# A change to a kernel

A Trainium2 kernel in Tile for eight cores. Each change is traced through the code before it is run; then its result is given, and at the end why.

## The inputs

From the reference program:

~~~python
kernel_name = 'mk_vit_tower_d1_tok_img1024_r4_a5115e'
~~~

The reference program's inputs, by name, type and shape, before any split over the cores:

~~~text
x: bfloat16 [64, 3, 96, 96]
L0_tok_W: bfloat16 [256, 768]
L0_tok_b: bfloat16 [256]
L0_attn_wq: bfloat16 [256, 256]
L0_attn_bq: bfloat16 [256]
L0_attn_wk: bfloat16 [256, 256]
L0_attn_bk: bfloat16 [256]
L0_attn_wv: bfloat16 [256, 256]
L0_attn_bv: bfloat16 [256]
L0_attn_wo: bfloat16 [256, 256]
L0_attn_bo: bfloat16 [256]
L0_attn_gamma: bfloat16 [256]
L0_attn_beta: bfloat16 [256]
L0_ffn_gate_w: bfloat16 [256, 8]
L0_ffn_w1: bfloat16 [8, 256, 1024]
L0_ffn_w2: bfloat16 [8, 1024, 256]
~~~

## The kernel

This version passes the check below.

~~~python
import numpy as np
import ml_dtypes
import concourse.bass as bass
import concourse.tile as tile
from concourse import mybir
from concourse.libnrt import ArmIdentity
from concourse.replica_groups import get_dma_mask_from_physical
ACT = mybir.ActivationFunctionType
ALU = mybir.AluOpType
AX = mybir.AxisListType
BF = mybir.dt.bfloat16
F16 = mybir.dt.float16
F32 = mybir.dt.float32
def input_shard_spec():
    return {"x": (("core_a", "core_b", "hbm"), None, None, None)}
def _consts():
    eye = np.eye(128, dtype=np.float32)
    nsel = np.zeros((128, 128), np.float32)
    kmask = np.zeros((128, 1), np.float32)
    pmask = np.zeros((128, 2), np.float32)
    for p in range(128):
        pmask[p, 1 - (p // 16) % 2] = -1e30
    dmask = np.zeros((128, 288), np.float32)
    for b in range(2):
        nsel[64 * b:64 * b + 36, 64 * b:64 * b + 64] = -1.0
        kmask[64 * b + 36:64 * b + 64] = -1e30
        dmask[64 * b:64 * b + 36] = np.repeat(np.eye(36), 8, axis=1)
    esel = np.zeros((128, 64), np.float32)
    for p in range(4):
        for d in range(16):
            esel[32 * p + 16 + d, 16 * p + d] = 1.0
    iota = np.broadcast_to(np.arange(1, 19, dtype=np.float32), (72, 18))
    dm = np.zeros((72, 2, 72), np.float32)
    for t in range(72):
        dm[t, t // 36, t] = 1.0
    om = np.zeros((1, 2, 72), np.float32)
    om[0, 0, 36:] = -1.0
    om[0, 1, :36] = -1.0
    off = np.zeros((64, 1), np.float32)
    off[32:] = 9.0
    rsum = np.zeros((64, 32), np.float32)
    for i in range(2):
        rsum[32 * i:32 * i + 32] = np.eye(32)
    return eye, nsel, kmask, pmask, dmask, esel, iota, dm.reshape(72, 144), om.reshape(1, 144), off, rsum
def kernel(tc, ins, outs):
    nc = tc.nc
    out = outs[0]
    x = ins["x"]
    eye, nsel_n, kmask_n, pmask_n, dmask_n, esel_n, iota_n, dm_n, om_n, off_n, rsum_n = _consts()
    bfn, hn = ml_dtypes.bfloat16, np.float16
    V, A, G, T = nc.vector, nc.scalar, nc.gpsimd, nc.tensor
    with (
        tc.tile_pool(name="sb", bufs=1) as sb,
        tc.tile_pool(name="wk", bufs=4) as wk,
    ):
        pool = []
        def newpool(name):
            if pool:
                endpool()
            cm = tc.tile_pool(name=name, bufs=1, space=bass.MemoryType.PSUM)
            pool.append(cm)
            pool.append(cm.__enter__())
            pool.reverse()
        def endpool():
            pool.pop().__exit__(None, None, None)
            pool.pop()
        def pO(shape, dt=F32, name="po"):
            return pool[0].tile(shape, dt, name=name, tag="O", bufs=7)
        def pP(shape, dt=F32, name="pp"):
            return pool[0].tile(shape, dt, name=name, tag="P", bufs=4)
        def pA(shape, dt=F32, name="pa"):
            return pool[0].tile(shape, dt, name=name, tag="A", bufs=3)
        def pB(shape, dt=F32, name="pb"):
            return pool[0].tile(shape, dt, name=name, tag="B", bufs=2)
        def const(arr, dt, name):
            t = sb.tile(list(arr.shape), dt, name=name)
            d = nc.inline_tensor(np.ascontiguousarray(arr), name="c_" + name)
            return t, d
        newpool("ps1")
        def load(arr, dt, name, eng):
            t, d = const(arr, dt, name)
            eng.dma_start(out=t[:], in_=d[:])
            return t
        A.add_instruction(mybir.InstLoadActFuncSet(name=nc.get_next_instruction_name(), act_func_set_id=6, ins=[], outs=[]))
        xp = sb.tile([96, 3, 768], BF, name="xp")
        Wsb = sb.tile([128, 2, 768], BF, name="Wsb")
        Wv = ins["L0_tok_W"].rearrange("(k p) f -> p k f", p=128)
        xv = [x[:, c].rearrange("b (g y) w -> b g (y w)", y=8) for c in range(3)]
        nc.sync.dma_start(out=xp[:, 0], in_=xv[0])
        nc.scalar.dma_start(out=xp[:, 1], in_=xv[1])
        idb = load(eye.astype(bfn), BF, "idb", nc.sync)
        nc.scalar.dma_start(out=xp[:, 2], in_=xv[2])
        nc.sync.dma_start(out=Wsb[:, :, 0:384], in_=Wv[:, :, 0:384])
        nc.scalar.dma_start(out=Wsb[:, :, 384:768], in_=Wv[:, :, 384:768])
        btok = sb.tile([1, 256], BF, name="btok")
        nc.sync.dma_start(out=btok[:], in_=ins["L0_tok_b"][:].unsqueeze(0))
        brow = sb.tile([36, 4, 32], BF, name="brow")
        V.memset(brow[:], 0.0)
        for s, o16, nm in ((0, 0, "bq"), (1, 0, "bk"), (1, 16, "bv")):
            nc.sync.dma_start(out=brow[32 * s:32 * s + 4, :, o16:o16 + 16], in_=ins["L0_attn_" + nm].rearrange("(g j d) -> g j d", g=4, j=4))
        wqr = sb.tile([128, 2, 256], BF, name="wqr")
        wkr = sb.tile([128, 2, 256], BF, name="wkr")
        wvr = sb.tile([128, 2, 256], BF, name="wvr")
        nc.sync.dma_start(out=wkr[:], in_=ins["L0_attn_wk"].rearrange("(k p) n -> p k n", p=128))
        nc.sync.dma_start(out=wvr[:], in_=ins["L0_attn_wv"].rearrange("(k p) n -> p k n", p=128))
        nc.sync.dma_start(out=wqr[:], in_=ins["L0_attn_wq"].rearrange("(k p) n -> p k n", p=128))
        rep = {}
        for nm in ("bo", "gamma", "beta"):
            rep[nm] = sb.tile([72, 256], BF, name="rep_" + nm)
            nc.sync.dma_start(out=rep[nm][:], in_=ins["L0_attn_" + nm][:].partition_broadcast(72))
        esel = load(esel_n.astype(hn), F16, "esel", nc.sync)
        nsel = load(nsel_n.astype(bfn), BF, "nsel", nc.sync)
        pmask = load(pmask_n, F32, "pmask", nc.sync)
        kmask = load(kmask_n, F32, "kmask", nc.sync)
        dmask = load(dmask_n.astype(bfn), BF, "dmask", nc.sync)
        wor = sb.tile([128, 8, 256], BF, name="wor")
        for p in range(4):
            nc.sync.dma_start(out=wor[32 * p:32 * p + 32], in_=ins["L0_attn_wo"].rearrange("(j r) n -> r j n", r=32))
        gw = sb.tile([128, 2, 8], BF, name="gw")
        nc.sync.dma_start(out=gw[:], in_=ins["L0_ffn_gate_w"].rearrange("(k p) n -> p k n", p=128))
        dm = load(dm_n, F32, "dm", nc.sync)
        om = load(om_n, F32, "om", nc.sync)
        iota = load(iota_n.astype(np.float32), F32, "iota", nc.sync)
        off = load(off_n, F32, "off", nc.sync)
        rsum = load(rsum_n.astype(hn), F16, "rsum", nc.sync)
        w1 = sb.tile([128, 8, 2, 1024], BF, name="w1")
        w2 = sb.tile([128, 8, 8, 256], BF, name="w2")
        for e in range(8):
            nc.sync.dma_start(out=w1[:, e], in_=ins["L0_ffn_w1"][e].rearrange("(k p) h -> p k h", p=128))
        for e in range(8):
            nc.sync.dma_start(out=w2[:, e], in_=ins["L0_ffn_w2"][e].rearrange("(k p) c -> p k c", p=128))
        wm = sb.tile([128, 512], BF, name="wm")
        V.memset(wm[:], 0.0)
        wz = [sb.tile([128, 128], BF, name=f"wz{i}") for i in range(2)]
        for i in range(2):
            G.memset(wz[i][:], 0.0)
        ones = sb.tile([1, 72], BF, name="ones")
        V.memset(ones[:], 1.0)
        onef = sb.tile([1, 32], F32, name="onef")
        V.memset(onef[:], 1.0)
        eps = sb.tile([72, 1], F32, name="eps")
        V.memset(eps[:], 1e-5)
        QC = sb.tile([128, 1184], F16, name="QC")
        KC = sb.tile([128, 1184], F16, name="KC")
        V.memset(QC[:, 1152:1184], 0.0)
        V.memset(KC[:, 1152:1184], 0.0)
        V2 = sb.tile([128, 16, 4, 2, 16], F16, name="V2")
        ones2 = sb.tile([128, 32], F16, name="ones2")
        V.memset(ones2[:], 1.0)
        mx = [sb.tile([128, 4, 8], BF, name=f"mx{i}") for i in range(2)]
        R = [sb.tile([128, 4, 36, 8], BF, name=f"R{i}") for i in range(2)]
        m9 = sb.tile([64, 16], F32, name="m9")
        G.memset(m9[:], -5.0)
        idh = sb.tile([128, 128], F16, name="idh")
        G.tensor_copy(out=idh[:], in_=idb[:])
        wq = sb.tile([128, 2, 16, 32], BF, name="wq")
        G.memset(wq[:, :, :, 16:32], 0.0)
        wkv = sb.tile([128, 2, 16, 32], BF, name="wkv")
        for k in range(2):
            G.tensor_copy(out=wkv[:, k, :, 0:16], in_=wkr[:, k].rearrange("p (j d) -> p j d", d=16))
            G.tensor_copy(out=wkv[:, k, :, 16:32], in_=wvr[:, k].rearrange("p (j d) -> p j d", d=16))
            G.tensor_copy(out=wq[:, k, :, 0:16], in_=wqr[:, k].rearrange("p (j d) -> p j d", d=16))
        Sel = sb.tile([72, 4, 8, 32], F16, name="Sel")
        SelA = sb.tile([72, 3, 8, 64], F16, name="SelA")
        SelB = sb.tile([72, 8, 32], F16, name="SelB")
        hT = [sb.tile([128, 8 * 72 + 16], BF, name=f"hT{e}") for e in range(8)]
        wps = pool[0].tile([128, 512], F32, name="wps", tag="W", bufs=1)
        def warm(n, t=wps, w=512, l=wm):
            for _ in range(n):
                T.matmul(t[:, 0:w], lhsT=l[:, 0:128], rhs=wm[:, 0:w], start=True, stop=True)
        warm(4)
        xT = sb.tile([128, 6, 288], BF, name="xT")
        xr = sb.tile([96, 3, 6, 128], BF, name="xr")
        WT = sb.tile([128, 6, 256], BF, name="WT")
        def xtr(c):
            V.tensor_copy(out=xr[:, c].rearrange("q g (y w) -> q y g w", w=16), in_=xp[:, c].rearrange("q (y g w) -> q y g w", g=6, w=16))
            t = pO([128, 6, 96], BF, name="xtp")
            for g in range(6):
                T.transpose(out=t[:, g, :], in_=xr[:, c, g, :], identity=idb[0:96, 0:96])
            (V.tensor_copy if c == 2 else A.copy)(xT[:, c * 2:c * 2 + 2, :].rearrange("p y (b g) -> p g b y", g=6), t[:].rearrange("p g (b y) -> p g b y", y=2))
        def wtr(half):
            t = pO([128, 3, 256], BF, name="wtp")
            for f in range(3):
                for k in range(2):
                    T.transpose(out=t[:, f, k * 128:(k + 1) * 128],
                                in_=Wsb[:, k, (half * 3 + f) * 128:(half * 3 + f + 1) * 128], identity=idb[:])
            (V.tensor_copy if half == 0 else A.copy)(WT[:, half * 3:half * 3 + 3, :], t[:])
        xtr(0)
        xtr(1)
        xtr(2)
        wtr(0)
        wtr(1)
        xn = sb.tile([72, 4, 256], F16, name="xn")
        xnb = sb.tile([72, 4, 256], F16, name="xnb")
        hs = sb.tile([72, 4, 256], F32, name="hs")
        hb = sb.tile([72, 4, 256], F32, name="hb")
        def stats(src, name):
            st = wk.tile([72, 6], F32, name="st", tag="st")
            V.bn_stats(out=st[:], in_=src)
            mv = wk.tile([72, 2], F32, name="mv", tag="mv")
            V.bn_aggr(out=mv[:], in_=st[:])
            lv = wk.tile([72, 1], F32, name="lv", tag="lv")
            A.activation(lv[:], mv[:, 1:2], ACT.Ln, bias=eps[:])
            rs = wk.tile([72, 1], F32, name="rs", tag="rs")
            A.activation(rs[:], lv[:], ACT.Exp, scale=-0.5)
            return mv, rs
        xnT = sb.tile([128, 2, 288], F16, name="xnT")
        hps = []
        def embed(p):
            hp = pO([72, 256], name="hp")
            o = hp[:]
            T.matmul(o, lhsT=ones[:], rhs=btok[:], start=True, stop=False)
            for f in range(6):
                T.matmul(o, lhsT=xT[:, f, p * 72:p * 72 + 72], rhs=WT[:, f, :], start=False, stop=(f == 5))
            mv, rs = stats(o, "1")
            V.tensor_scalar(out=xn[:, p], in0=o, scalar1=mv[:, 0:1], scalar2=rs[:], op0=ALU.subtract, op1=ALU.mult)
            A.copy(hs[:, p], o)
            G.tensor_tensor(out=xnb[:, p], in0=xn[:, p], in1=rep["bo"][:], op=ALU.add)
            G.tensor_tensor(out=hb[:, p], in0=hs[:, p], in1=rep["beta"][:], op=ALU.add)
        xtt = {}
        def xntr(p):
            if p % 2 == 0:
                xtt[0] = pO([128, 2, 2, 72], F16, name="xntp")
            t = xtt[0][:, p % 2]
            for k in range(2):
                T.transpose(out=t[:, k], in_=xn[:, p, k * 128:(k + 1) * 128], identity=idh[0:72, 0:72])
            (V.tensor_copy if p < 2 else A.copy)(xnT[:, :, p * 72:p * 72 + 72], t)
        embed(0)
        embed(1)
        embed(2)
        embed(3)
        G.memset(Sel[:], 0.0)
        G.memset(SelA[:], 0.0)
        G.memset(SelB[:], 0.0)
        for e in range(8):
            G.memset(hT[e][:, 576:592], 0.0)
        bcol = sb.tile([128, 2, 4], F32, name="bcol")
        bt = pO([128, 36], BF, name="bt")
        T.transpose(out=bt[:], in_=brow[:].rearrange("g j r -> g (j r)"), identity=idb[0:36, 0:36])
        V.tensor_copy(out=bcol[:, 0], in_=bt[:, 0:4])
        V.tensor_copy(out=bcol[:, 1], in_=bt[:, 32:36])
        for p in range(4):
            xntr(p)
            warm(2 if p < 3 else 0)
        QK1 = [sb.tile([128, 4, 288], F16, name=f"QK1_{s}") for s in range(2)]
        for g in range(4):
            for s, w in ((0, wq), (1, wkv)):
                t = pO([128, 288], name="qk1")
                for k in range(2):
                    T.matmul(t[:], lhsT=w[:, k, 4 * g:4 * g + 4, :].rearrange("f j r -> f (j r)"), rhs=xnT[:, k, :],
                             start=(k == 0), stop=(k == 1))
                if s == 0:
                    V.tensor_scalar(out=QK1[s][:, g, :], in0=t[:], scalar1=bcol[:, s, g:g + 1], scalar2=None, op0=ALU.add)
                else:
                    A.activation(QK1[s][:, g, :], t[:], ACT.Identity, bias=bcol[:, s, g:g + 1])
        for jj in range(4):
            for s, dst in ((0, QC), (1, KC)):
                t = pO([128, 4, 72], name="qk2")
                for p in range(4):
                    T.matmul(t[32 * p:32 * p + 32], lhsT=idh[:, 32 * jj:32 * jj + 32], rhs=QK1[s][:, :, p * 72:p * 72 + 72],
                             start=True, stop=True)
                (V.tensor_copy if s == 0 else A.copy)(
                    dst[:, 0:1152].rearrange("r (t g j) -> r j g t", g=4, j=4)[:, jj], t[:])
        newpool("ps2")
        ctxT = sb.tile([128, 576], F16, name="ctxT")
        PTs = [sb.tile([128, 2, 8, 36], F16, name=f"PT{i}") for i in range(4)]
        tS, tT = {}, {}
        def spots(i):
            for hh in range(8):
                for ab in range(2):
                    for p in range(4):
                        yield hh, ab, p, i * 576 + (hh * 2 + ab) * 36
        def two(name):
            return [pP([128, 2, 512], name=name) for _ in range(2)]
        def doS(i):
            S = tS[i] = two("S")
            for hh, ab, p, c0 in spots(i):
                T.matmul(S[p // 2][64 * ab:64 * ab + 64, p % 2, hh * 36:hh * 36 + 36],
                         lhsT=QC[32 * p:32 * p + 16, c0:c0 + 64], rhs=KC[32 * p:32 * p + 16, c0:c0 + 36], start=True, stop=True)
        def doMax(i):
            S = tS[i]
            for g in range(2):
                V.tensor_reduce(out=mx[i][:, 2 * g:2 * g + 2, :], in_=S[g][:, :, 0:288].rearrange("q p (h k) -> q p h k", k=36),
                                op=ALU.max, axis=AX.X)
        def doR(i):
            for g in range(2):
                V.tensor_tensor(out=R[i][:, 2 * g:2 * g + 2], in0=mx[i][:, 2 * g:2 * g + 2, :].unsqueeze(2).to_broadcast([128, 2, 36, 8]),
                                in1=dmask[:].rearrange("p (q h) -> p q h", h=8).unsqueeze(1).to_broadcast([128, 2, 36, 8]), op=ALU.mult)
        def doST(i):
            ST = tT[i] = tT[i] if i in tT else two("ST")
            for hh, ab, p, c0 in spots(i):
                T.matmul(ST[p // 2][64 * ab:64 * ab + 64, p % 2, hh * 36:hh * 36 + 36],
                         lhsT=KC[32 * p:32 * p + 16, c0:c0 + 64], rhs=QC[32 * p:32 * p + 16, c0:c0 + 36],
                         start=(hh == 0), stop=False, skip_group_check=True)
        def doN(i):
            ST = tT[i]
            for p in range(4):
                T.matmul(ST[p // 2][:, p % 2, 0:288], lhsT=nsel[:], rhs=R[i][:, p].rearrange("q k h -> q h k"),
                         start=False, stop=True, skip_group_check=True)
            for g in range(2):
                A.activation(PTs[2 * i + g][:].rearrange("k p h q -> k p (h q)"), ST[g][:, :, 0:288], ACT.Exp, scale=0.25, bias=kmask[:])
        def doAV(i):
            N, D = two("C")
            for ab in range(2):
                for p in range(4):
                    T.matmul(D[32 * p:32 * p + 32, ab, 0:288], lhsT=ones2[64 * ab:64 * ab + 36, :],
                             rhs=PTs[2 * i + p // 2][64 * ab:64 * ab + 36, p % 2].rearrange("k h q -> k (h q)"), start=True, stop=True)
            for hh in range(8):
                for ab in range(2):
                    for p in range(4):
                        T.matmul(N[32 * p:32 * p + 32, ab, hh * 36:hh * 36 + 36],
                                 lhsT=V2[64 * ab:64 * ab + 36, i * 8 + hh, p].rearrange("k b d -> k (b d)"),
                                 rhs=PTs[2 * i + p // 2][64 * ab:64 * ab + 36, p % 2, hh, :], start=True, stop=True)
            rc = wk.tile([128, 2, 288], F32, name="rc", tag="rc", bufs=2)
            A.activation(rc[:], D[:, :, 0:288], ACT.Ln)
            tp = []
            for par in range(2):
                rp = wk.tile([128, 2, 144], F32, name="rp", tag="rp", bufs=4)
                A.activation(rp[:], rc[:, :, par:288:2], ACT.Exp, scale=-1.0, bias=pmask[:, par:par + 1])
                t = wk.tile([128, 2, 144], F16, name="tp", tag="tp", bufs=4)
                V.tensor_tensor(out=t[:], in0=N[:, :, par:288:2], in1=rp[:], op=ALU.mult)
                tp.append(t)
            V.tensor_tensor(out=ctxT[:, i * 288:i * 288 + 288].rearrange("r (h b c) -> r b h c", h=8, b=2),
                            in0=tp[0][:].rearrange("r b (h c) -> r b h c", h=8), in1=tp[1][:].rearrange("r b (h c) -> r b h c", h=8), op=ALU.add)
        def doV(banks, n0):
            for n, (bk, cnt) in enumerate(banks):
                for m in range(cnt):
                    h8 = n0 + 3 * n + m
                    for ab in range(2):
                        c0 = (h8 * 2 + ab) * 36
                        T.matmul(bk[64 * ab:64 * ab + 64, m * 64:m * 64 + 64], lhsT=KC[:, c0:c0 + 64], rhs=esel[:], start=True, stop=True)
                h0 = n0 + 3 * n
                A.copy(V2[:, h0:h0 + cnt], bk[:, 0:64 * cnt].rearrange("k (h p d) -> k h p d", h=cnt, p=4)
                       .unsqueeze(3).to_broadcast([128, cnt, 4, 2, 16]))
        def spare(tiles):
            return [t[:, b, 288:480] for t in tiles for b in range(2)]
        doS(0)
        doMax(0)
        tT[0] = two("ST")
        doV([(b, 3) for b in spare(tT[0])], 0)
        doST(0)
        doR(0)
        doS(1)
        doN(0)
        doMax(1)
        doR(1)
        sp1 = spare(tS[1])
        doV([(sp1[0], 3), (sp1[1], 1)], 12)
        doST(1)
        doN(1)
        doAV(0)
        doAV(1)
        opt = [pP([72, 2, 512], name="ops") for _ in range(2)]
        ops = [opt[p // 2][:, p % 2, 0:256] for p in range(4)]
        for p in range(4):
            T.matmul(ops[p], lhsT=idh[0:72, 0:72], rhs=xnb[:, p], start=True, stop=False, skip_group_check=True)
        h2 = sb.tile([72, 4, 256], F32, name="h2")
        x2 = sb.tile([72, 4, 256], F16, name="x2")
        x2T = sb.tile([128, 2, 288], F16, name="x2T")
        ctv = ctxT[:].rearrange("r (t j) -> r j t", j=8)
        for j in range(8):
            for p in range(4):
                T.matmul(ops[p], lhsT=ctv[32 * p:32 * p + 32, j, :], rhs=wor[32 * p:32 * p + 32, j, :],
                         start=False, stop=(j == 7), skip_group_check=True)
        def col(nm):
            return sb.tile([72, 4], F32, name=nm)
        def bstats(src, mv):
            st = wk.tile([72, 6], F32, name="st", tag="st")
            V.bn_stats(out=st[:], in_=src)
            V.bn_aggr(out=mv, in_=st[:])
        def rsq(mv, rs, lv, p0, n):
            A.activation(lv[:, p0:p0 + n], mv[:, p0:p0 + n, 1], ACT.Ln, bias=eps[:])
            A.activation(rs[:, p0:p0 + n], lv[:, p0:p0 + n], ACT.Exp, scale=-0.5)
        mvA = sb.tile([72, 4, 2], F32, name="mvA")
        mvB = sb.tile([72, 4, 2], F32, name="mvB")
        lvA, rsA, lvB, rsB, nmA, nmB = (col(n) for n in ("lvA", "rsA", "lvB", "rsB", "nmA", "nmB"))
        t1 = sb.tile([72, 4, 256], F32, name="t1")
        def nmr(nm, mv, rs, p):
            V.scalar_tensor_tensor(out=nm[:, p:p + 1], in0=mv[:, p, 0:1], scalar=-1.0, in1=rs[:, p:p + 1], op0=ALU.mult, op1=ALU.mult)
        def lnT(p):
            V.scalar_tensor_tensor(out=t1[:, p], in0=ops[p], scalar=mvA[:, p, 0:1], in1=rep["gamma"][:], op0=ALU.subtract, op1=ALU.mult)
        def lnH(p):
            V.scalar_tensor_tensor(out=h2[:, p], in0=t1[:, p], scalar=rsA[:, p:p + 1], in1=hb[:, p], op0=ALU.mult, op1=ALU.add)
            bstats(h2[:, p], mvB[:, p])
        ngm = col("ngm")
        gs = col("gs")
        ge = sb.tile([72, 4, 8], F32, name="ge")
        def lnX(p, act):
            if act:
                nmr(nmB, mvB, rsB, p)
                A.activation(x2[:, p], h2[:, p], ACT.Identity, scale=rsB[:, p:p + 1], bias=nmB[:, p:p + 1])
            else:
                V.tensor_scalar(out=x2[:, p], in0=h2[:, p], scalar1=mvB[:, p, 0:1], scalar2=rsB[:, p:p + 1], op0=ALU.subtract, op1=ALU.mult)
        def lnG(p):
            xpt = pP([128, 2, 72], F16, name="x2tp")
            sct = pP([72, 8], F32, name="sc")
            for k in range(2):
                T.transpose(out=xpt[:, k], in_=x2[:, p, k * 128:(k + 1) * 128], identity=idh[0:72, 0:72])
            V.tensor_copy(out=x2T[:, :, p * 72:p * 72 + 72], in_=xpt[:])
            for k in range(2):
                T.matmul(sct[:], lhsT=x2T[:, k, p * 72:p * 72 + 72], rhs=gw[:, k, :], start=(k == 0), stop=(k == 1))
            V.tensor_reduce(out=ngm[:, p:p + 1], in_=sct[:], op=ALU.max, axis=AX.X, negate=True)
            A.activation(ge[:, p], sct[:], ACT.Exp, bias=ngm[:, p:p + 1], accum_out=gs[:, p:p + 1])
        for p in range(4):
            bstats(ops[p], mvA[:, p])
        rsq(mvA, rsA, lvA, 0, 4)
        for p in (2, 3, 1):
            lnT(p)
        nmr(nmA, mvA, rsA, 0)
        A.activation(t1[:, 0], ops[0], ACT.Identity, scale=rsA[:, 0:1], bias=nmA[:, 0:1])
        G.tensor_tensor(out=t1[:, 0], in0=t1[:, 0], in1=rep["gamma"][:], op=ALU.mult)
        G.tensor_tensor(out=h2[:, 0], in0=t1[:, 0], in1=hb[:, 0], op=ALU.add)
        lnH(2)
        lnH(3)
        rsq(mvB, rsB, lvB, 2, 2)
        lnH(1)
        lnX(2, False)
        lnX(3, False)
        bstats(h2[:, 0], mvB[:, 0])
        rsq(mvB, rsB, lvB, 0, 2)
        lnG(2)
        lnG(3)
        lnX(1, False)
        lnX(0, True)
        lnG(1)
        lnG(0)
        h2a = sb.tile([108, 2, 256], F32, name="h2a")
        nc.sync.dma_start(out=h2a[36:108, 1], in_=h2[:, 2])
        nc.sync.dma_start(out=h2a[0:72, 0], in_=h2[:, 0])
        nc.sync.dma_start(out=h2a[72:108, 0], in_=h2[0:36, 1])
        nc.sync.dma_start(out=h2a[0:36, 1], in_=h2[36:72, 1])
        newpool("ps3")
        ptt = pA([128, 2, 512], name="pt")
        pt = ptt[0:64, 0, 0:72]
        for i in range(2):
            T.matmul(pt[32 * i:32 * i + 32], lhsT=onef[:], rhs=om[:, i * 72:i * 72 + 72], start=True, stop=False, skip_group_check=True)
        wt = pA([128, 2, 512], name="wt")
        dmy = sb.tile([72, 1], F32, name="dmy")
        A.activation(dmy[:], ge[:, 0, 0:1], ACT.Gelu)
        V.reciprocal(out=gs[:], in_=gs[:])
        pr = sb.tile([72, 4, 8], F32, name="pr")
        V.tensor_tensor(out=pr[:], in0=ge[:], in1=gs[:].unsqueeze(2).to_broadcast([72, 4, 8]), op=ALU.mult)
        for i in range(2):
            T.matmul(pt[32 * i:32 * i + 32], lhsT=pr[:].rearrange("t p e -> t (p e)"), rhs=dm[:, i * 72:i * 72 + 72],
                     start=False, stop=True, skip_group_check=True)
        G.tensor_copy(out=wz[0][0:72, 0:32], in_=pr[:].rearrange("t p e -> t (p e)"))
        warm(10, wt[:, 0], 256, wz[0])
        m8 = sb.tile([64, 8], F32, name="m8")
        V.max(out=m8[:], in_=pt)
        wr = sb.tile([64, 72], F32, name="wr")
        V.match_replace(out=wr[:], in_to_replace=m8[:], in_values=pt, imm_value=-2.0)
        V.max(out=m9[:, 8:16], in_=wr[:])
        wr2 = sb.tile([64, 72], F32, name="wr2")
        V.match_replace(out=wr2[:], in_to_replace=m9[:, 1:9], in_values=wr[:], imm_value=-2.0)
        selm = sb.tile([64, 72], F32, name="selm")
        V.tensor_scalar(out=selm[:], in0=wr2[:], scalar1=-1.5, scalar2=None, op0=ALU.is_lt)
        cum = sb.tile([64, 72], F32, name="cum")
        V.tensor_tensor_scan(out=cum[:], data0=selm[:], data1=selm[:], initial=off[:], op0=ALU.add, op1=ALU.max)
        code = sb.tile([64, 72], F16, name="code")
        V.tensor_tensor(out=code[:], in0=cum[:], in1=selm[:], op=ALU.mult)
        G.tensor_copy(out=wz[1][0:64, 0:8], in_=code[:, 0:8])
        cd = pB([72, 4, 8], name="cd")
        T.matmul(cd[:].rearrange("t p e -> t (p e)"), lhsT=code[:], rhs=rsum[:], start=True, stop=True)
        warm(2, wt[:, 1], 256, wz[1])
        xin = [[sb.tile([128, 4, 72], F16, name=f"xin{q}{ch}") for ch in range(2)] for q in range(2)]
        for q in range(2):
            for hf in range(2):
                V.tensor_tensor(out=Sel[:, hf * 2:hf * 2 + 2, q * 4:q * 4 + 4, 0:18],
                                in0=cd[:, hf * 2:hf * 2 + 2, q * 4:q * 4 + 4].unsqueeze(3).to_broadcast([72, 2, 4, 18]),
                                in1=iota[:].unsqueeze(1).unsqueeze(1).to_broadcast([72, 2, 4, 18]), op=ALU.is_equal)
            ts = [pA([128, 2, 512], name="xinp")[:, 0], pB([128, 512], name="xinp")]
            for ch in range(2):
                for p in range(4):
                    T.matmul(ts[ch][:, p * 72:p * 72 + 72], lhsT=x2[:, p, ch * 128:(ch + 1) * 128],
                             rhs=Sel[:, p, q * 4:q * 4 + 4, 0:18], start=True, stop=True)
            for ch in range(2):
                (V.tensor_copy if ch == 1 else A.copy)(
                    xin[q][ch][:].rearrange("c e (p s) -> c p e s", s=18),
                    ts[ch][:, 0:288].rearrange("c (p e s) -> c p e s", p=4, s=18))
            for p in range(4):
                dst = SelA[:, p, q * 4:q * 4 + 4, 18 * p:18 * p + 18] if p < 3 else SelB[:, q * 4:q * 4 + 4, 0:18]
                G.tensor_tensor(out=dst, in0=Sel[:, p, q * 4:q * 4 + 4, 0:18],
                                in1=pr[:, p, q * 4:q * 4 + 4].unsqueeze(2).to_broadcast([72, 4, 18]), op=ALU.mult)
        ysA = [sb.tile([128, 256], BF, name=f"ysA{m}") for m in range(4)]
        ysB = [sb.tile([128, 128], BF, name=f"ysB{i}") for i in range(4)]
        mineA = [sb.tile([108, 256], BF, name=f"mineA{g}") for g in range(2)]
        mineB = sb.tile([72, 256], BF, name="mineB")
        everyA = sb.tile([108, 7, 2, 256], BF, name="everyA")
        everyB = sb.tile([72, 7, 256], BF, name="everyB")
        def ffn1(e):
            t = pA([128, 2, 512], name="l1")
            for k8 in range(8):
                for k in range(2):
                    T.matmul(t[:, k8 // 4, (k8 % 4) * 72:(k8 % 4) * 72 + 72], lhsT=w1[:, e, k, k8 * 128:(k8 + 1) * 128],
                             rhs=xin[e // 4][k][:, e % 4, :], start=(k == 0), stop=(k == 1))
            A.activation(hT[e][:, 0:576].rearrange("p (b c) -> p b c", b=2), t[:, :, 0:288], ACT.Gelu)
        def ffn2A(m):
            y = pB([128, 256], name="y")
            for k8 in range(8):
                for e2 in range(2):
                    e = 2 * m + e2
                    T.matmul(y[64 * e2:64 * e2 + 64, :], lhsT=hT[e][:, k8 * 72:k8 * 72 + 64],
                             rhs=w2[:, e, k8, :], start=(k8 == 0), stop=(k8 == 7), skip_group_check=True)
            V.tensor_copy(out=ysA[m][:], in_=y[:])
        yB = []
        def ffn2B(q, ks):
            if ks[0] == 0:
                yB.append(pB([128, 256], name="y"))
            y = yB[q]
            for k8 in ks:
                for e4 in range(4):
                    e = q * 4 + e4
                    T.matmul(y[32 * e4:32 * e4 + 32, :], lhsT=hT[e][:, k8 * 72 + 54:k8 * 72 + 86],
                             rhs=w2[:, e, k8, :], start=(k8 == 0), stop=(k8 == 7), skip_group_check=True)
            if ks[-1] == 7:
                for i in range(2):
                    V.tensor_copy(out=ysB[2 * q + i][:], in_=y[:, 128 * i:128 * i + 128])
        SWT = sb.tile([128, 14, 72], F16, name="SWT")
        def swt():
            swp = pB([128, 14, 72], F16, name="swp")
            for m in range(4):
                for p in range(3):
                    T.transpose(out=swp[:, 3 * m + p, :], in_=SelA[:, p, 2 * m:2 * m + 2, :].rearrange("t e s -> t (e s)"), identity=idh[0:72, 0:72])
            for q in range(2):
                T.transpose(out=swp[:, 12 + q, :], in_=SelB[:, q * 4:q * 4 + 4, :].rearrange("t e s -> t (e s)"), identity=idh[0:72, 0:72])
            V.tensor_copy(out=SWT[:], in_=swp[:])
        fo = []
        def combA(ms):
            for m in ms:
                for g in range(2):
                    if m == 0:
                        fo.append(pA([108, 2, 512], name="fo")[:, 0, 0:256])
                    T.matmul(fo[g], lhsT=SWT[:, 3 * m:3 * m + 3, :].rearrange("s p t -> s (p t)")[:, 108 * g:108 * g + 108], rhs=ysA[m][:],
                             start=(m == 0), stop=(m == 3), skip_group_check=True)
            if ms[-1] == 3:
                for g in range(2):
                    V.tensor_tensor(out=mineA[g][:], in0=fo[g], in1=h2a[:, g], op=ALU.add)
        def combB(q):
            for i in range(2):
                T.matmul(foB[:, i, 0:128], lhsT=SWT[:, 12 + q, :], rhs=ysB[2 * q + i][:], start=(q == 0), stop=(q == 1), skip_group_check=True)
        for e in range(4):
            ffn1(e)
        ffn2A(0)
        ffn1(4)
        ffn1(5)
        ffn2A(1)
        ffn1(6)
        ffn1(7)
        swt()
        ffn2A(2)
        combA([0, 1])
        ffn2A(3)
        combA([2])
        ffn2B(0, range(4))
        combA([3])
        ffn2B(0, range(4, 8))
        ffn2B(1, range(8))
        foB = pA([72, 2, 512], name="foB")
        combB(0)
        combB(1)
        V.tensor_tensor(out=mineB[:].rearrange("t (i c) -> t i c", i=2), in0=foB[:, :, 0:128], in1=h2[:, 3].rearrange("t (i c) -> t i c", i=2), op=ALU.add)
        endpool()
        ov = out.rearrange("(r b) t c -> r (b t) c", r=8)
        parts = [(everyA[:, :, g], mineA[g][:], ov[:, 108 * g:108 * g + 108, :].rearrange("r q c -> q r c")) for g in range(2)]
        parts.append((everyB[:], mineB[:], ov[:, 216:288, :].rearrange("r q c -> q r c")))
        peers = {int(a.logical): a.pa for a in (ArmIdentity(k, n=128) for k in range(128))}
        with tc.collective(replica_groups=[list(range(8))], shared_outs=[everyA[:], everyB[:]], sems=3) as cc:
            for arm in tc.SwitchCoreId([mybir.EngineType.Pool, mybir.EngineType.SP], n=128):
                rank = arm.logical % 8
                if rank == 0:
                    cc.wait_entry_barrier(synchronizes=[everyA[:], everyB[:]])
                    inc = sum(bin(get_dma_mask_from_physical(peers[arm.logical + r].phys, arm.pa.phys)).count("1") for r in range(1, 8))
                    for sem, (ev, mn, o) in zip(cc.sems, parts):
                        cc.wait_inc(sem, inc, acquire=[ev])
                        nc.sync.dma_start(out=o[:, 0], in_=mn)
                        nc.sync.dma_start(out=o[:, 1:8], in_=ev)
                else:
                    to = peers[arm.logical - rank]
                    for sem, (ev, mn, o) in zip(cc.sems, parts):
                        cc.remote_dma(ev[:, rank - 1], mn, remote_sem=sem, pid=to.pnc, routing_id=to.rid,
                                      dma_engine_mask=get_dma_mask_from_physical(arm.pa.phys, to.phys))
~~~

## The check

Each version is built for the chip and then run in the instruction-level simulator with its race detector on. The run must end, and the outputs must be finite and agree with the reference within bounds. A version can fail by a data race, a semaphore race, a deadlock, NaN or inf, wrong values, a read of memory that it has not written, or a refusal by the build. The simulator fills memory that was never written with NaN and refuses most reads of bytes that still belong to an earlier tile. Tile gives a tile its slot at its first write; tiles of one tag take their slots in the order in which the code first writes them, while other ready work may be reordered; a deadlock over slots is found when the kernel is built.

## Change 1, to the kernel above

~~~diff
--- before.py
+++ after.py
@@ -98,6 +98,10 @@
         V.memset(brow[:], 0.0)
         for s, o16, nm in ((0, 0, "bq"), (1, 0, "bk"), (1, 16, "bv")):
             nc.sync.dma_start(out=brow[32 * s:32 * s + 4, :, o16:o16 + 16], in_=ins["L0_attn_" + nm].rearrange("(g j d) -> g j d", g=4, j=4))
+        won = sb.tile([128, 2, 256], BF, name="won")
+        nc.sync.dma_start(out=won[:], in_=ins["L0_attn_wo"].rearrange("(k p) n -> p k n", p=128))
+        gw = sb.tile([128, 2, 8], BF, name="gw")
+        nc.sync.dma_start(out=gw[:], in_=ins["L0_ffn_gate_w"].rearrange("(k p) n -> p k n", p=128))
         wqr = sb.tile([128, 2, 256], BF, name="wqr")
         wkr = sb.tile([128, 2, 256], BF, name="wkr")
         wvr = sb.tile([128, 2, 256], BF, name="wvr")
@@ -105,19 +109,14 @@
         nc.sync.dma_start(out=wvr[:], in_=ins["L0_attn_wv"].rearrange("(k p) n -> p k n", p=128))
         nc.sync.dma_start(out=wqr[:], in_=ins["L0_attn_wq"].rearrange("(k p) n -> p k n", p=128))
         rep = {}
-        for nm in ("bo", "gamma", "beta"):
-            rep[nm] = sb.tile([72, 256], BF, name="rep_" + nm)
-            nc.sync.dma_start(out=rep[nm][:], in_=ins["L0_attn_" + nm][:].partition_broadcast(72))
+        for nm, n, src in (("bo", 72, "L0_attn_bo"), ("gamma", 128, "L0_attn_gamma"), ("beta", 72, "L0_attn_beta"), ("btok", 72, "L0_tok_b")):
+            rep[nm] = sb.tile([n, 256], BF, name="rep_" + nm)
+            nc.sync.dma_start(out=rep[nm][:], in_=ins[src][:].partition_broadcast(n))
         esel = load(esel_n.astype(hn), F16, "esel", nc.sync)
         nsel = load(nsel_n.astype(bfn), BF, "nsel", nc.sync)
         pmask = load(pmask_n, F32, "pmask", nc.sync)
         kmask = load(kmask_n, F32, "kmask", nc.sync)
         dmask = load(dmask_n.astype(bfn), BF, "dmask", nc.sync)
-        wor = sb.tile([128, 8, 256], BF, name="wor")
-        for p in range(4):
-            nc.sync.dma_start(out=wor[32 * p:32 * p + 32], in_=ins["L0_attn_wo"].rearrange("(j r) n -> r j n", r=32))
-        gw = sb.tile([128, 2, 8], BF, name="gw")
-        nc.sync.dma_start(out=gw[:], in_=ins["L0_ffn_gate_w"].rearrange("(k p) n -> p k n", p=128))
         dm = load(dm_n, F32, "dm", nc.sync)
         om = load(om_n, F32, "om", nc.sync)
         iota = load(iota_n.astype(np.float32), F32, "iota", nc.sync)
@@ -125,14 +124,30 @@
         rsum = load(rsum_n.astype(hn), F16, "rsum", nc.sync)
         w1 = sb.tile([128, 8, 2, 1024], BF, name="w1")
         w2 = sb.tile([128, 8, 8, 256], BF, name="w2")
-        for e in range(8):
+        W2 = sb.tile([128, 2, 521], F16, name="W2")
+        wor = sb.tile([128, 8, 521], F16, name="wor")
+        wdr = tc.tile_pool(name="dr", bufs=1, space=bass.MemoryType.DRAM)
+        wdram = wdr.__enter__().tile([256, 521], F16, name="wdram")
+        def load1(e):
             nc.sync.dma_start(out=w1[:, e], in_=ins["L0_ffn_w1"][e].rearrange("(k p) h -> p k h", p=128))
-        for e in range(8):
-            nc.sync.dma_start(out=w2[:, e], in_=ins["L0_ffn_w2"][e].rearrange("(k p) c -> p k c", p=128))
+        load1(0)
+        load1(1)
+        def load2():
+            nc.sync.dma_start(out=wdram[:].rearrange("(k p) n -> p k n", p=128), in_=W2[:])
+            for p in range(4):
+                nc.sync.dma_start(out=wor[32 * p:32 * p + 32], in_=wdram[:].rearrange("(j r) n -> r j n", r=32))
+            for e in range(2, 8):
+                load1(e)
+            for e in range(8):
+                nc.sync.dma_start(out=w2[:, e], in_=ins["L0_ffn_w2"][e].rearrange("(k p) c -> p k c", p=128))
         wm = sb.tile([128, 512], BF, name="wm")
         V.memset(wm[:], 0.0)
-        wz = [sb.tile([128, 128], BF, name=f"wz{i}") for i in range(2)]
-        for i in range(2):
+        o256 = sb.tile([128, 128], BF, name="o256")
+        G.memset(o256[:], 1.0 / 256)
+        gwx = sb.tile([128, 2, 9], F16, name="gwx")
+        G.memset(gwx[:], 1.0 / 256)
+        wz = [sb.tile([128, 128], BF, name=f"wz{i}") for i in range(3)]
+        for i in range(3):
             G.memset(wz[i][:], 0.0)
         ones = sb.tile([1, 72], BF, name="ones")
         V.memset(ones[:], 1.0)
@@ -165,10 +180,64 @@
         SelB = sb.tile([72, 8, 32], F16, name="SelB")
         hT = [sb.tile([128, 8 * 72 + 16], BF, name=f"hT{e}") for e in range(8)]
         wps = pool[0].tile([128, 512], F32, name="wps", tag="W", bufs=1)
-        def warm(n, t=wps, w=512, l=wm):
+        def warm(n, t=wps, w=512, l=wm, start=True):
             for _ in range(n):
-                T.matmul(t[:, 0:w], lhsT=l[:, 0:128], rhs=wm[:, 0:w], start=True, stop=True)
+                T.matmul(t[:, 0:w], lhsT=l[:, 0:128], rhs=wm[:, 0:w], start=start, stop=True, skip_group_check=not start)
         warm(4)
+        jk = [sb.tile([128, 256], BF, name=f"jk{i}") for i in range(2)]
+        wmean = sb.tile([128, 2], F32, name="wmean")
+        bmean = sb.tile([72, 1], F32, name="bmean")
+        boc = sb.tile([72, 256], F16, name="boc")
+        bb = sb.tile([72, 256], F16, name="bb")
+        def wprep():
+            for k in range(2):
+                A.activation(jk[0][:], won[:, k], ACT.Identity, scale=1.0 / 256, accum_out=wmean[:, k:k + 1])
+            A.activation(jk[0][0:72], rep["bo"][:], ACT.Identity, scale=1.0 / 256, accum_out=bmean[:])
+            G.tensor_tensor(out=boc[:], in0=rep["bo"][:], in1=bmean[:].to_broadcast([72, 256]), op=ALU.subtract)
+            G.tensor_tensor(out=W2[:, :, 0:256], in0=won[:], in1=wmean[:].unsqueeze(2).to_broadcast([128, 2, 256]), op=ALU.subtract)
+            G.tensor_tensor(out=W2[:, :, 256:512], in0=W2[:, :, 0:256], in1=rep["gamma"][:].unsqueeze(1).to_broadcast([128, 2, 256]), op=ALU.mult)
+            G.tensor_tensor(out=bb[:], in0=rep["beta"][:], in1=rep["btok"][:], op=ALU.add)
+        gxg = sb.tile([128, 2, 9], F16, name="gxg")
+        S1 = sb.tile([72, 4, 9], F32, name="S1")
+        cT = sb.tile([128, 2, 2, 72], F16, name="cT")
+        def gprep():
+            gm = pO([128, 8], name="gm")
+            for k in range(2):
+                T.matmul(gm[:], lhsT=o256[:], rhs=gw[:, k, :], start=(k == 0), stop=(k == 1))
+            V.tensor_tensor(out=gwx[:, :, 0:8], in0=gw[:], in1=gm[:].unsqueeze(1).to_broadcast([128, 2, 8]), op=ALU.subtract)
+            wg = pO([128, 6, 9], name="wgp")
+            for f in range(6):
+                for k in range(2):
+                    T.matmul(wg[:, f, :], lhsT=Wsb[:, k, f * 128:(f + 1) * 128], rhs=gwx[:, k, :], start=(k == 0), stop=(k == 1))
+            wgs = sb.tile([128, 6, 9], F16, name="wgs")
+            V.tensor_copy(out=wgs[:], in_=wg[:])
+            gt = pO([128, 2, 72], BF, name="gtp")
+            for k in range(2):
+                T.transpose(out=gt[:, k], in_=rep["gamma"][0:72, k * 128:(k + 1) * 128], identity=idb[0:72, 0:72])
+            V.tensor_tensor(out=gxg[:], in0=gwx[:], in1=gt[:, :, 0:1].to_broadcast([128, 2, 9]), op=ALU.mult)
+            ct = pO([128, 2, 2, 72], F16, name="ctp")
+            for i, v in enumerate((boc, bb)):
+                for k in range(2):
+                    T.transpose(out=ct[:, i, k], in_=v[:, k * 128:(k + 1) * 128], identity=idh[0:72, 0:72])
+            A.copy(cT[:], ct[:])
+            s1 = pO([72, 4, 9], name="s1p")
+            for p in range(4):
+                for k in range(2):
+                    T.matmul(s1[:, p, :], lhsT=cT[:, 1, k, :], rhs=gwx[:, k, :], start=(k == 0), stop=False)
+                for f in range(6):
+                    T.matmul(s1[:, p, :], lhsT=xT[:, f, p * 72:p * 72 + 72], rhs=wgs[:, f, :], start=False, stop=(f == 5))
+            V.tensor_copy(out=S1[:], in_=s1[:])
+            wt_ = pO([128, 2, 256], F16, name="wotp")
+            for k in range(2):
+                for n in range(2):
+                    T.transpose(out=wt_[:, n, k * 128:(k + 1) * 128], in_=W2[:, k, 256 + n * 128:256 + (n + 1) * 128], identity=idh[:])
+            wts = sb.tile([128, 2, 256], F16, name="wts")
+            A.copy(wts[:], wt_[:])
+            wog = pO([128, 2, 9], name="wogp")
+            for k in range(2):
+                for n in range(2):
+                    T.matmul(wog[:, k, :], lhsT=wts[:, n, k * 128:(k + 1) * 128], rhs=gwx[:, n, :], start=(n == 0), stop=(n == 1))
+            V.tensor_copy(out=W2[:, :, 512:521], in_=wog[:])
         xT = sb.tile([128, 6, 288], BF, name="xT")
         xr = sb.tile([96, 3, 6, 128], BF, name="xr")
         WT = sb.tile([128, 6, 256], BF, name="WT")
@@ -185,6 +254,7 @@
                     T.transpose(out=t[:, f, k * 128:(k + 1) * 128],
                                 in_=Wsb[:, k, (half * 3 + f) * 128:(half * 3 + f + 1) * 128], identity=idb[:])
             (V.tensor_copy if half == 0 else A.copy)(WT[:, half * 3:half * 3 + 3, :], t[:])
+        wprep()
         xtr(0)
         xtr(1)
         xtr(2)
@@ -215,7 +285,7 @@
             mv, rs = stats(o, "1")
             V.tensor_scalar(out=xn[:, p], in0=o, scalar1=mv[:, 0:1], scalar2=rs[:], op0=ALU.subtract, op1=ALU.mult)
             A.copy(hs[:, p], o)
-            G.tensor_tensor(out=xnb[:, p], in0=xn[:, p], in1=rep["bo"][:], op=ALU.add)
+            G.tensor_tensor(out=xnb[:, p], in0=xn[:, p], in1=boc[:], op=ALU.add)
             G.tensor_tensor(out=hb[:, p], in0=hs[:, p], in1=rep["beta"][:], op=ALU.add)
         xtt = {}
         def xntr(p):
@@ -229,6 +299,9 @@
         embed(1)
         embed(2)
         embed(3)
+        xng = sb.tile([72, 4, 256], F16, name="xng")
+        for p in range(4):
+            G.tensor_tensor(out=xng[:, p], in0=xnb[:, p], in1=rep["gamma"][0:72], op=ALU.mult)
         G.memset(Sel[:], 0.0)
         G.memset(SelA[:], 0.0)
         G.memset(SelB[:], 0.0)
@@ -242,6 +315,8 @@
         for p in range(4):
             xntr(p)
             warm(2 if p < 3 else 0)
+        gprep()
+        load2()
         QK1 = [sb.tile([128, 4, 288], F16, name=f"QK1_{s}") for s in range(2)]
         for g in range(4):
             for s, w in ((0, wq), (1, wkv)):
@@ -350,99 +425,93 @@
         doN(1)
         doAV(0)
         doAV(1)
-        opt = [pP([72, 2, 512], name="ops") for _ in range(2)]
-        ops = [opt[p // 2][:, p % 2, 0:256] for p in range(4)]
+        opt = [pP([128, 2, 512], name="ops") for _ in range(2)]
+        ops = [opt[p // 2][0:72, p % 2, 0:256] for p in range(4)]
         for p in range(4):
             T.matmul(ops[p], lhsT=idh[0:72, 0:72], rhs=xnb[:, p], start=True, stop=False, skip_group_check=True)
+        G.tensor_copy(out=wz[2][:, 0:8], in_=PTs[3][:, 0, 0, 0:8])
+        warm(9, opt[0][:, 0, 256:512], 256, wz[2], False)
         h2 = sb.tile([72, 4, 256], F32, name="h2")
         x2 = sb.tile([72, 4, 256], F16, name="x2")
-        x2T = sb.tile([128, 2, 288], F16, name="x2T")
         ctv = ctxT[:].rearrange("r (t j) -> r j t", j=8)
         for j in range(8):
             for p in range(4):
-                T.matmul(ops[p], lhsT=ctv[32 * p:32 * p + 32, j, :], rhs=wor[32 * p:32 * p + 32, j, :],
+                T.matmul(ops[p], lhsT=ctv[32 * p:32 * p + 32, j, :], rhs=wor[32 * p:32 * p + 32, j, 0:256],
                          start=False, stop=(j == 7), skip_group_check=True)
-        def col(nm):
-            return sb.tile([72, 4], F32, name=nm)
-        def bstats(src, mv):
+        ogt = [pP([72, 2, 512], name="ogs") for _ in range(2)]
+        ogs = [ogt[p // 2][:, p % 2] for p in range(4)]
+        for p in range(4):
+            for k in range(2):
+                T.matmul(ogs[p][:, 256:265], lhsT=xnT[:, k, p * 72:p * 72 + 72], rhs=gxg[:, k, :], start=(k == 0), stop=False, skip_group_check=True)
+            for k in range(2):
+                T.matmul(ogs[p][:, 256:265], lhsT=cT[:, 0, k, :], rhs=gxg[:, k, :], start=False, stop=False, skip_group_check=True)
+            T.matmul(ogs[p][:, 0:256], lhsT=idh[0:72, 0:72], rhs=xng[:, p], start=False, stop=False, skip_group_check=True)
+        for j in range(8):
+            for p in range(4):
+                T.matmul(ogs[p][:, 0:265], lhsT=ctv[32 * p:32 * p + 32, j, :], rhs=wor[32 * p:32 * p + 32, j, 256:521],
+                         start=False, stop=(j == 7), skip_group_check=True)
+        mv = sb.tile([72, 2, 2], F32, name="mvA")
+        va = sb.tile([72, 2], F32, name="va")
+        lA = [sb.tile([72, 2], F32, name=f"lA{g}") for g in range(2)]
+        rA = [sb.tile([72, 2], F32, name=f"rA{g}") for g in range(2)]
+        for p in (0, 1):
             st = wk.tile([72, 6], F32, name="st", tag="st")
-            V.bn_stats(out=st[:], in_=src)
-            V.bn_aggr(out=mv, in_=st[:])
-        def rsq(mv, rs, lv, p0, n):
-            A.activation(lv[:, p0:p0 + n], mv[:, p0:p0 + n, 1], ACT.Ln, bias=eps[:])
-            A.activation(rs[:, p0:p0 + n], lv[:, p0:p0 + n], ACT.Exp, scale=-0.5)
-        mvA = sb.tile([72, 4, 2], F32, name="mvA")
-        mvB = sb.tile([72, 4, 2], F32, name="mvB")
-        lvA, rsA, lvB, rsB, nmA, nmB = (col(n) for n in ("lvA", "rsA", "lvB", "rsB", "nmA", "nmB"))
-        t1 = sb.tile([72, 4, 256], F32, name="t1")
-        def nmr(nm, mv, rs, p):
-            V.scalar_tensor_tensor(out=nm[:, p:p + 1], in0=mv[:, p, 0:1], scalar=-1.0, in1=rs[:, p:p + 1], op0=ALU.mult, op1=ALU.mult)
-        def lnT(p):
-            V.scalar_tensor_tensor(out=t1[:, p], in0=ops[p], scalar=mvA[:, p, 0:1], in1=rep["gamma"][:], op0=ALU.subtract, op1=ALU.mult)
-        def lnH(p):
-            V.scalar_tensor_tensor(out=h2[:, p], in0=t1[:, p], scalar=rsA[:, p:p + 1], in1=hb[:, p], op0=ALU.mult, op1=ALU.add)
-            bstats(h2[:, p], mvB[:, p])
-        ngm = col("ngm")
-        gs = col("gs")
+            V.bn_stats(out=st[:], in_=ops[p])
+            V.bn_aggr(out=mv[:, p], in_=st[:])
+        for p in (2, 3):
+            A.activation(jk[0][0:72], ops[p], ACT.Square, scale=1.0 / 16, accum_out=va[:, p - 2:p - 1])
+        for g, src in ((0, mv[:, :, 1]), (1, va[:])):
+            A.activation(lA[g][:], src, ACT.Ln, bias=eps[:])
+            A.activation(rA[g][:], lA[g][:], ACT.Exp, scale=-0.5)
+        sx = sb.tile([72, 4, 9], F32, name="sx")
+        nm = [sb.tile([72, 1], F32, name=f"nm{p}") for p in range(4)]
+        vb = sb.tile([72, 4], F32, name="vb")
+        for p in range(4):
+            rs = rA[p // 2][:, p % 2:p % 2 + 1]
+            V.scalar_tensor_tensor(out=sx[:, p], in0=ogs[p][:, 256:265], scalar=rs, in1=S1[:, p], op0=ALU.mult, op1=ALU.add)
+            V.tensor_scalar(out=nm[p][:], in0=sx[:, p, 8:9], scalar1=-1.0, scalar2=None, op0=ALU.mult)
+            V.scalar_tensor_tensor(out=h2[:, p], in0=ogs[p][:, 0:256], scalar=rs, in1=hb[:, p], op0=ALU.mult, op1=ALU.add)
+            A.activation(jk[1][0:72], h2[:, p], ACT.Square, bias=nm[p][:], accum_out=vb[:, p:p + 1])
+        smx = sb.tile([72, 4], F32, name="smx")
+        V.tensor_reduce(out=smx[:], in_=sx[:, :, 0:8], op=ALU.max, axis=AX.X)
+        lx = sb.tile([72, 4, 8], F32, name="lx")
+        V.tensor_tensor(out=lx[:], in0=sx[:, :, 0:8], in1=smx[:].unsqueeze(2).to_broadcast([72, 4, 8]), op=ALU.subtract)
+        lB = sb.tile([72, 4], F32, name="lB")
+        rB = sb.tile([72, 4], F32, name="rB")
+        A.activation(lB[:], vb[:], ACT.Ln, scale=1.0 / 256, bias=eps[:])
+        A.activation(rB[:], lB[:], ACT.Exp, scale=-0.5)
+        lz = sb.tile([72, 4, 8], F32, name="lz")
+        V.tensor_tensor(out=lz[:], in0=lx[:], in1=rB[:].unsqueeze(2).to_broadcast([72, 4, 8]), op=ALU.mult)
         ge = sb.tile([72, 4, 8], F32, name="ge")
-        def lnX(p, act):
-            if act:
-                nmr(nmB, mvB, rsB, p)
-                A.activation(x2[:, p], h2[:, p], ACT.Identity, scale=rsB[:, p:p + 1], bias=nmB[:, p:p + 1])
-            else:
-                V.tensor_scalar(out=x2[:, p], in0=h2[:, p], scalar1=mvB[:, p, 0:1], scalar2=rsB[:, p:p + 1], op0=ALU.subtract, op1=ALU.mult)
-        def lnG(p):
-            xpt = pP([128, 2, 72], F16, name="x2tp")
-            sct = pP([72, 8], F32, name="sc")
-            for k in range(2):
-                T.transpose(out=xpt[:, k], in_=x2[:, p, k * 128:(k + 1) * 128], identity=idh[0:72, 0:72])
-            V.tensor_copy(out=x2T[:, :, p * 72:p * 72 + 72], in_=xpt[:])
-            for k in range(2):
-                T.matmul(sct[:], lhsT=x2T[:, k, p * 72:p * 72 + 72], rhs=gw[:, k, :], start=(k == 0), stop=(k == 1))
-            V.tensor_reduce(out=ngm[:, p:p + 1], in_=sct[:], op=ALU.max, axis=AX.X, negate=True)
-            A.activation(ge[:, p], sct[:], ACT.Exp, bias=ngm[:, p:p + 1], accum_out=gs[:, p:p + 1])
+        A.activation(ge[:], lz[:], ACT.Exp)
+        gs = sb.tile([72, 4], F32, name="gs")
+        V.tensor_reduce(out=gs[:], in_=ge[:], op=ALU.add, axis=AX.X)
+        nb = sb.tile([72, 4], F32, name="nb")
         for p in range(4):
-            bstats(ops[p], mvA[:, p])
-        rsq(mvA, rsA, lvA, 0, 4)
-        for p in (2, 3, 1):
-            lnT(p)
-        nmr(nmA, mvA, rsA, 0)
-        A.activation(t1[:, 0], ops[0], ACT.Identity, scale=rsA[:, 0:1], bias=nmA[:, 0:1])
-        G.tensor_tensor(out=t1[:, 0], in0=t1[:, 0], in1=rep["gamma"][:], op=ALU.mult)
-        G.tensor_tensor(out=h2[:, 0], in0=t1[:, 0], in1=hb[:, 0], op=ALU.add)
-        lnH(2)
-        lnH(3)
-        rsq(mvB, rsB, lvB, 2, 2)
-        lnH(1)
-        lnX(2, False)
-        lnX(3, False)
-        bstats(h2[:, 0], mvB[:, 0])
-        rsq(mvB, rsB, lvB, 0, 2)
-        lnG(2)
-        lnG(3)
-        lnX(1, False)
-        lnX(0, True)
-        lnG(1)
-        lnG(0)
+            G.tensor_tensor(out=nb[:, p:p + 1], in0=nm[p][:], in1=rB[:, p:p + 1], op=ALU.mult)
         h2a = sb.tile([108, 2, 256], F32, name="h2a")
-        nc.sync.dma_start(out=h2a[36:108, 1], in_=h2[:, 2])
         nc.sync.dma_start(out=h2a[0:72, 0], in_=h2[:, 0])
         nc.sync.dma_start(out=h2a[72:108, 0], in_=h2[0:36, 1])
         nc.sync.dma_start(out=h2a[0:36, 1], in_=h2[36:72, 1])
+        nc.sync.dma_start(out=h2a[36:108, 1], in_=h2[:, 2])
         newpool("ps3")
         ptt = pA([128, 2, 512], name="pt")
         pt = ptt[0:64, 0, 0:72]
         for i in range(2):
             T.matmul(pt[32 * i:32 * i + 32], lhsT=onef[:], rhs=om[:, i * 72:i * 72 + 72], start=True, stop=False, skip_group_check=True)
         wt = pA([128, 2, 512], name="wt")
+        x2t = [x2[:, p] for p in range(4)]
+        for p in range(3):
+            A.activation(x2t[p], h2[:, p], ACT.Identity, scale=rB[:, p:p + 1], bias=nb[:, p:p + 1])
         dmy = sb.tile([72, 1], F32, name="dmy")
-        A.activation(dmy[:], ge[:, 0, 0:1], ACT.Gelu)
+        A.activation(dmy[:], x2[:, 2, 0:1], ACT.Gelu)
         V.reciprocal(out=gs[:], in_=gs[:])
         pr = sb.tile([72, 4, 8], F32, name="pr")
         V.tensor_tensor(out=pr[:], in0=ge[:], in1=gs[:].unsqueeze(2).to_broadcast([72, 4, 8]), op=ALU.mult)
         for i in range(2):
             T.matmul(pt[32 * i:32 * i + 32], lhsT=pr[:].rearrange("t p e -> t (p e)"), rhs=dm[:, i * 72:i * 72 + 72],
                      start=False, stop=True, skip_group_check=True)
+        V.tensor_scalar(out=x2t[3], in0=h2[:, 3], scalar1=nm[3][:], scalar2=rB[:, 3:4], op0=ALU.add, op1=ALU.mult)
         G.tensor_copy(out=wz[0][0:72, 0:32], in_=pr[:].rearrange("t p e -> t (p e)"))
         warm(10, wt[:, 0], 256, wz[0])
         m8 = sb.tile([64, 8], F32, name="m8")
@@ -579,3 +648,4 @@
                     for sem, (ev, mn, o) in zip(cc.sems, parts):
                         cc.remote_dma(ev[:, rank - 1], mn, remote_sem=sem, pid=to.pnc, routing_id=to.rid,
                                       dma_engine_mask=get_dma_mask_from_physical(arm.pa.phys, to.phys))
+        wdr.__exit__(None, None, None)
~~~

### Trace

1. Hunks in order.
- Loads: `won` and `gw` move early. `rep` gains `btok`, and `gamma` grows to 128 partitions. The four `wor` DMAs go.
- New `W2` and `wor` (521 F16 columns) and DRAM tile `wdram` in pool `wdr`. `load2` defers `wor`, most of `w1`, and `w2`. New constants `o256`, `gwx`, `wz[2]`.
- `warm` gains `start`. `wprep` centres `wo` and `bo`. `gprep` uses seven `O` tiles.
- `embed` adds `boc`; `xng` is new; `gprep()` and `load2()` are called before QK1.
- `opt` widens to 128 partitions, with nine `warm` matmuls into `opt[0][:, 0, 256:512]`. New `ogt` tiles. Both norms, the gate and `x2` are rewritten.
- `wdr.__exit__` at the end.

2. Are all bytes of `W2` written before `load2` reads them? Columns 0:256 and 256:512 come from two GpSimd ops in `wprep`, and 512:521 from `V.tensor_copy(out=W2[:, :, 512:521], in_=wog[:])`. That makes 521 columns for both k, all traced before `load2()`. `wdram` is a tile, so its write and four reads get tracked edges. Row j*32+r goes to partition 32p+r, slot j, for p=0..3 and j=0..7, as in the old `wor` view.

3. Can the sync queue block itself? The `wdram` store waits for `W2`, which needs `won`, `gamma`, `gw` and `idb`, all issued earlier on sync or scalar. `w1[2..7]` and `w2` only follow it in the code, with no dependency on it, and their first reader is the FFN. No cycle.

4. PSUM slots in `ps1`: tag `O` has 7 banks and `W` one, 8 in all. `gprep` writes gm, wgp, gtp, ctp, s1p, wotp, wogp in that order. Each is evacuated by V or A without needing a later `O` tile. Widest is `wotp`, 2*256*2 = 1024 bytes.

5. Groups in one bank. In `wg`, f=0 runs k=0 with start and k=1 accumulating, and f=5 does the same at columns 45:54. Each start clears bits but not earlier data, and no group interleaves. `s1p` per p runs two bias terms, then six patch terms with `start=False` on the same columns. `wog` starts at n=0. These sums hold.

6. Operands. `gwx` 0:8 gets `gw - gm` with one PSUM input; column 8 stays 1/256. `gxg` reads one PSUM input, a broadcast column of transposed gamma. The new GpSimd ops read SBUF only. Transposes write the input dtype: BF for gamma, F16 for `boc`, `bb`, `W2`. Mixed BF/F16 matmul operands occur already in `xnT` with `wq`.

7. Algebra. `xn` has zero row mean, and `boc` and `W2[:, :, 0:256]` are centred, so `ops` has mean zero up to rounding. For p=2,3 `Square` with scale 1/16 sums x²/256, the variance. `ogs[:, 0:256]` holds gamma times `ops`: `xng = xnb * gamma`, plus context times gamma-scaled `W2`. Then `h2 = ogs*rs + hb`, matching the old value.

8. Columns 256:265: `xnT` and `boc` against `gxg`, plus context against `wog`, give gamma·ops·gwx. `S1` is (beta + btok + patches·W)·gwx, which is `hb`·gwx. So `sx` 0:8 is h2·(gw − column mean) and column 8 is the mean. `nm` is minus the mean, and `vb/256` is the variance. The logits are `sx*rB`, subtracting the max before the positive scale is legal, and `x2` is `(h2 + nm)*rB` in both forms. The factors are F16 or BF as before, though routing is a ranking, so a close pair could flip.

9. `ogs[p]` accumulation. The first write is columns 256:265 with `start=(k == 0)` on 72 partitions. The Trainium skill's PSUM page says a first_mm matmul clears bits over the whole bank on the quadrants written, partitions 0 to 95 here. The next `start=False` write to 0:256 therefore overwrites. Later j=0..7 writes of 265 columns add. Each p has its own bank, so the four row tiles 32p never share one.

10. `warm(9, opt[0][:, 0, 256:512], 256, wz[2], False)`. On quadrants 0 to 2, `ops[0]`'s start cleared the bits, so the first warm matmul overwrites and eight add zeros (`wm` is zero, `wz[2]` finite). `ops[0]` is columns 0:256, so it is untouched.

11. What about partitions 96 to 127, which `ops[0]` does not reach? The `P` order is S0, ST0, S1, ST1, C0, C1, opt, ogt, so `opt[0]` likely takes a C0 slot. There the last matmuls left bits on columns 0:288 (D) or 252:288 (N). Warm columns 256:288 in that quadrant would add zero to C0's old finite data, an implicit read of an earlier tile's bytes. Whether the simulator refuses an accumulate there is not shown by printed lines. No instruction reads columns 256:512 of `opt[0]`, so no value depends on it, and the bytes are finite, not unwritten.

12. `P` slots: opt plus ogt is 4 tiles of 2 banks, equal to `bufs=4`. `ogt` waits for C1, released after the `Ln` and the two products into `tp` have read it; the accumulating `ops` matmuls read only `ctxT` and `wor`. `ps3` opens after all readers of `ps2` are traced, so the slots close.

13. Names. `mv` at top level does not disturb `stats`, whose `mv` is local. `nm` becomes a list after its last use as a loop string. `x2t` slices are written before the `Sel` matmuls. `dmy` reads `x2[:, 2]`, already written by A. `jk` junk outputs are rewritten under tracking.

14. Space. Additions are about 2.1 KB for `W2`, 4.2 for wider `wor`, 2 for `xng` and some 6 of smaller tiles; removals are `t1` 4 KB and `x2T` 1.1 KB. Net is 9 to 10 KB on about 202 KB, which brings the two SBUF pools to about 212,400 bytes a partition, against about 212,800; the margin is only a few hundred bytes.

15. Pool nesting: `wdr` (DRAM) stays open while the PSUM pools close and reopen, and exits inside the SBUF pools after the collective. A cross-space nesting check is not visible, so nothing rests on it.

16. Weighing: no certain fault was followed to an output. The riskiest new access is the `start=False` warm on quadrant 3 (G if refused); the line that limits it is `ops = [opt[p // 2][0:72, p % 2, 0:256] ...]`, which keeps every reader off those bytes. Second is a routing flip (F). The forecast is a pass.

Verdict before the run: it passes the check (chance of passing: 66 in 100).

### Result

The version read memory that it had not written, or went out of bounds.

~~~text
concourse.bass_interp.WorkerFailure: Worker process crashed during simulation: 1 (exit code 1), 2 (exit code 1), 3 (exit code 1), 4 (exit code 1), 5 (exit code 1), 6 (exit code 1), 7 (exit code 1), 8 (exit code 1)
Worker 1 raised RuntimeError: Attempt to read data for psum tensor ops_1091 (id: 49) accessed memory that's potentially conflicting with
- C_922 (line 70, id: 46)
(The other workers' errors are in this exception's `raised`, and on stderr.)
~~~

## Trying a fix

Step 11 found this fault. The read of `ops_1091` is the accumulate of `warm(9, ..., False)` on partitions 96 to 127, where the bits of `C_922` still stand. The warm-up must stay on the 72 partitions whose bits the start of `ops[0]` clears.

~~~diff
--- before.py
+++ after.py
@@ -181,7 +181,7 @@
         hT = [sb.tile([128, 8 * 72 + 16], BF, name=f"hT{e}") for e in range(8)]
         wps = pool[0].tile([128, 512], F32, name="wps", tag="W", bufs=1)
-        def warm(n, t=wps, w=512, l=wm, start=True):
+        def warm(n, t=wps, w=512, l=wm, start=True, m=128):
             for _ in range(n):
-                T.matmul(t[:, 0:w], lhsT=l[:, 0:128], rhs=wm[:, 0:w], start=start, stop=True, skip_group_check=not start)
+                T.matmul(t[:, 0:w], lhsT=l[:, 0:m], rhs=wm[:, 0:w], start=start, stop=True, skip_group_check=not start)
         warm(4)
         jk = [sb.tile([128, 256], BF, name=f"jk{i}") for i in range(2)]
@@ -431,5 +431,5 @@
             T.matmul(ops[p], lhsT=idh[0:72, 0:72], rhs=xnb[:, p], start=True, stop=False, skip_group_check=True)
         G.tensor_copy(out=wz[2][:, 0:8], in_=PTs[3][:, 0, 0, 0:8])
-        warm(9, opt[0][:, 0, 256:512], 256, wz[2], False)
+        warm(9, opt[0][0:72, 0, 256:512], 256, wz[2], False, 72)
         h2 = sb.tile([72, 4, 256], F32, name="h2")
         x2 = sb.tile([72, 4, 256], F16, name="x2")
~~~

With 72 output partitions the nine matmuls touch only quadrants 0 to 2, whose bits the start of `ops[0]` cleared over the whole bank, so the first overwrites and the rest add to zeros. Other calls keep 128 columns through the default, and no tile is added. The risk left is behind the old stop: the rewritten norms, the gate's F16 products and a routing flip, none of which the failed run shows as sound. Chance of passing: 80 in 100.

The patched version passed the check.

The run confirms that keeping the nine matmuls on 72 partitions removes the refused read, and that nothing behind it fails the check; the patched version was not run on a chip. This is a cure: every one of the nine filler writes with `start=False` now falls on quadrants that the start of `ops[0]` cleared. The 72 partitions that the try called a must are one safe choice: that start cleared the bits of partitions 0 to 95, so a filler on 96 partitions would also keep off the old bits. It gives up the filler's last 56 output columns of the array and adds no wait. The three edits form one change and were run together.

## Why change 1 failed

The deciding rule joins two texts. By the Trainium skill's PSUM page a matmul without `first_mm` accumulates where the bit is set, and accumulating has to read the destination; the check refuses most reads of bytes that still belong to an earlier tile, this one among them. Before the change every matmul with `start=False` into the `ops` tiles wrote inside `ops[p]`, the same 72 partitions and 256 columns that the start had written.

By the page a chip would add zeros (`wm` is zero, `wz[2]` finite) to finite data in columns that no later instruction reads, so its results would not change.

The trace in hindsight. Step 11 reached the place, with the right quadrant and columns 256:288, then left it open with "Whether the simulator refuses an accumulate there is not shown by printed lines." The stated check does say that most reads of bytes still belonging to an earlier tile are refused. "No instruction reads columns 256:512 of `opt[0]`" overlooked that the warm matmul itself is the reader.

Step 16 named the access as the riskiest, but took the 72-partition slice in `ops` as its limit. That slice bounds later readers, and it is also what leaves partitions 96 to 127 unstarted. Comparing those 72 rows with the 128 columns of `l[:, 0:128]`, together with `start=False`, decides the case. Steps 9 and 10 hold, and the routing flip that step 16 feared did not show in the patched version's run.

To carry over. When a filler matmul is given `start=False` in a reused PSUM slot, check that an earlier start in this tile covered every bank and 32-partition quadrant it writes. Otherwise, where the bytes still belong to the previous tile and their bits are still set, it accumulates onto them, and this check refuses that even when zeros are added and nobody reads the result.
